# A change to a kernel

A Trainium2 kernel in raw Bass. Each change is traced through the code before it is run; then its result is given, and at the end why.

## The inputs

The reference program's inputs, by name, type and shape:

~~~text
x: float32 [2, 256, 512]
ctx_4096: float32 [2, 512, 512]
L0_xattn_x1_scale: float32 [1]
L0_xattn_x1_zp: float32 [1]
L0_xattn_x2_scale: float32 [1]
L0_xattn_x2_zp: float32 [1]
L0_ffn_c1_w: float32 [16, 512]
L0_ffn_c2_w: float32 [1792, 16]
L0_ffn_w1: float32 [1792, 512]
L0_ffn_w2t: float32 [1792, 512]
L1_xattn_Wq: float32 [512, 4096]
L1_xattn_bq: float32 [4096]
L1_xattn_Wkv: float32 [512, 2048]
L1_xattn_bkv: float32 [2048]
L1_xattn_Wo: float32 [4096, 512]
L1_xattn_bo: float32 [512]
L1_ffn_route_w: float32 [8, 512]
L1_ffn_A: float32 [8, 16, 512]
L1_ffn_Bw: float32 [8, 512, 16]
~~~

## The kernel

This version passes the check below. Parts that the changes do not touch are left out, as marked.

~~~python
from contextlib import ExitStack
import concourse.bass as bass
from concourse import mybir
ALU = mybir.AluOpType
ACT = mybir.ActivationFunctionType
AX_X = mybir.AxisListType.X
F32 = mybir.dt.float32
F32R = mybir.dt.float32r
BF16 = mybir.dt.bfloat16
P = 128
BATCH, SEQ, DIM, CTX = 2, 256, 512, 512
TOK = BATCH * SEQ
TT = TOK // P
KD = DIM // P
MT = CTX // P
INTER, BLK, RANK = 1792, 32, 16
CHUNK = 256
NCHUNK = INTER // CHUNK
CI = CHUNK // P
NHEAD, NKV, HDIM = 32, 8, 128
G = NHEAD // NKV
EXP, ER = 8, 128
EPS = 1e-5
QMAX = 255.0
CENTRE = 128.0
ROUND = 1.5 * 2.0 ** 23
SCALE = 1.0 / HDIM ** 0.5
RING = 5
UNITS = 16
def xattn_ffn_kernel(nc: bass.Bass, x_in, ctx_in, s1_in, z1_in, s2_in, z2_in, c1_in, c2_in, w1_in, w2_in,
                     wq_in, bq_in, wkv_in, bkv_in, wo_in, bo_in, route_in, a_in, bw_in, out):
    with ExitStack() as ctx:
        def sbuf(stack, name, shape, dt):
            return stack.enter_context(nc.sbuf_tensor(name, shape, dt))
        def pair(stack, name, shape):
            return (sbuf(stack, name + "_hi", shape, F32R), sbuf(stack, name + "_lo", shape, F32R))
        def sem(name):
            return ctx.enter_context(nc.semaphore(name))
        x = sbuf(ctx, "x", [P, TT, DIM], F32)
        ctxT = pair(ctx, "ctxT", [P, KD, BATCH * CTX])
        xT = pair(ctx, "xT", [P, KD, TOK])
# ... lines 42 to 48 left out
        bias_v = sbuf(ctx, "bias_v", [P, 1], F32)
# ... lines 50 to 61 left out
        neg_max = sbuf(ctx, "neg_max", [P, UNITS], F32)
        neg_bias = sbuf(ctx, "neg_bias", [P, UNITS], F32)
        exp_sum = sbuf(ctx, "exp_sum", [P, UNITS], F32)
        exp_inv = sbuf(ctx, "exp_inv", [P, UNITS], F32)
        w_raw = sbuf(ctx, "w_raw", [P, RING, 512], F32)
        wk = pair(ctx, "wk", [P, KD, HDIM])
        wv = pair(ctx, "wv", [P, KD, HDIM])
# ... lines 69 to 118 left out
        wo = pair(ctx, "wo", [P, G, DIM])
        prob = sbuf(ctx, "prob", [P, 4, CTX], F32)
        probT = [pair(ctx, f"probT{i}", [P, MT, 512]) for i in range(2)]
        o = pair(ctx, "o", [P, G, TOK])
        bank = [ctx.enter_context(nc.psum_tensor(f"bank{i}", [P, 512], F32)) for i in range(8)]
# ... lines 124 to 126 left out
        ld_w = [sem(f"ld_ring{s}") for s in range(RING)]
# ... lines 128 to 147 left out
        w_hi, w_lo = sem("w_hi"), sem("w_lo")
        proj_made, proj_hi, proj_read = sem("proj_made"), sem("proj_hi"), sem("proj_read")
        bias_set, bv_set = sem("bias_set"), sem("bv_set")
        s_made, max_made, exp_made, inv_made, prob_made = (
            sem(n) for n in ("s_made", "max_made", "exp_made", "inv_made", "prob_made"))
        nb_made = sem("nb_made")
        pT_made, pT_hi, pT_lo = sem("pT_made"), sem("pT_hi"), sem("pT_lo")
        o_made, o_hi, o_lo = sem("o_made"), sem("o_hi"), sem("o_lo")
        wo_made, wo_added = sem("wo_made"), sem("wo_added")
# ... lines 157 to 161 left out
        wq_cols = wq_in.rearrange("(k p) n -> k p n", p=P)
        wkv_cols = wkv_in.rearrange("(k p) n -> p k n", p=P)
        wo_rows = wo_in.rearrange("(g j p) d -> g j p d", j=G, p=P)
        def mm3(dst, left, right, start, stop, sl=None, sr=None):
            nc.tensor.matmul(dst, left(0), right(0), start=start, stop=False)
            nc.tensor.matmul(dst, left(0), right(1), start=False, stop=False)
            return nc.tensor.matmul(dst, left(1), right(0), start=False, stop=stop)
        block = ctx.enter_context(nc.Block())
        @block.sync
        def _(sp):
            for i, src in enumerate((s1_in, s2_in, z1_in, z2_in)):
                sp.dma_start(scal[:, i:i + 1], src.rearrange("(a n) -> a n", a=1).to_broadcast([P, 1])).then_inc(ld_scal, 16)
            sp.dma_start(x[:, :, :], x_rows).then_inc(ld_x, 16)
            for b in range(BATCH):
                sp.dma_start(ctx_raw[:, b * MT:(b + 1) * MT, :], ctx_rows[b]).then_inc(ld_ctx[b], 16)
            sp.dma_start(c2_raw[:, :, :], c2_in.rearrange("(i p) r -> p i r", p=P)).then_inc(ld_c2, 16)
            sp.wait_ge(pool_const, 1)
# ... lines 179 to 185 left out
            def weight(n, src, slot, shaped=False):
                if not isinstance(n, int) or n >= RING:
                    sp.wait_ge(w_lo, n - RING + 1)
                dst = w_raw[:, slot, :]
                if shaped:
                    dst = dst.rearrange("p (k n) -> p k n", k=KD)
                sp.dma_start(dst, src).then_inc(ld_w[slot], 16)
            def projection_weights(n0, s0, g):
                weight(n0, wkv_cols[:, :, bass.ts(g, HDIM)], s0 % RING, True)
                weight(n0 + 1, wkv_cols[:, :, bass.ds(g * HDIM + NKV * HDIM, HDIM)], (s0 + 1) % RING, True)
                for kk in range(KD):
                    weight(n0 + 2 + kk, wq_cols[kk, :, bass.ts(g, G * HDIM)], (s0 + 2 + kk) % RING)
            projection_weights(0, 0, 0)
            with sp.Fori(1, NCHUNK) as c:
# ... lines 200 to 202 left out
                sp.dma_start(w2_raw[:, :, :], w2_rows[c]).then_inc(ld_w2, 16)
            def out_weights(n0, s0, g):
                for j in range(G):
                    weight(n0 + j, wo_rows[g, j], (s0 + j) % RING)
            with sp.Fori(0, NKV - 1) as g:
                out_weights(6 + 10 * g, 6, g)
                projection_weights(10 + 10 * g, 10, g + 1)
            out_weights(6 + 10 * (NKV - 1), 6, NKV - 1)
            sp.wait_ge(proj_made, 10 * NKV)
            sp.dma_start(a_raw[:, :], a_in.rearrange("e r d -> (e r) d")).then_inc(ld_last, 16)
            sp.dma_start(r_raw[:, :], route_in).then_inc(ld_last, 16)
# ... lines 214 to 221 left out
        def _(pool):
# ... lines 223 to 228 left out
            nc.gpsimd.iota(desc[:, :, :], pattern=[[0, 16], [-1, BLK]], base=BLK, channel_multiplier=0,
                           allow_small_or_imprecise_dtypes=True).then_inc(pool_const, 1)
            nc.gpsimd.iota(desc8[:, :, :], pattern=[[0, TT], [-1, EXP]], base=EXP, channel_multiplier=0,
                           allow_small_or_imprecise_dtypes=True).then_inc(pool_const, 1)
            pool.wait_ge(pool_const, 3)
            nc.gpsimd.tensor_copy(ident_b[:, :], ident[:, :]).then_inc(pool_const, 1)
            def low_half(n, slot_count, slot, dst_hi, dst_lo, shaped=False):
                pool.wait_ge(w_hi, n + 1)
                src = w_raw[:, slot, :]
                if shaped:
                    src = src.rearrange("p (k n) -> p k n", k=KD)
                nc.gpsimd.tensor_tensor(dst_lo, src, dst_hi, ALU.subtract).then_inc(w_lo, 1)
            def projection_low(n0, s0):
                low_half(n0, None, s0 % RING, wk[0][:, :, :], wk[1][:, :, :], True)
                low_half(n0 + 1, None, (s0 + 1) % RING, wv[0][:, :, :], wv[1][:, :, :], True)
                for kk in range(KD):
                    low_half(n0 + 2 + kk, None, (s0 + 2 + kk) % RING, wq[0][:, kk, :], wq[1][:, kk, :])
            projection_low(0, 0)
            with pool.Fori(0, NCHUNK) as c:
                pool.wait_ge(w2_hi, c + 1)
                nc.gpsimd.tensor_tensor(w2[1][:, :, :], w2_raw[:, :, :], w2[0][:, :, :], ALU.subtract).then_inc(w2_lo, 1)
            def normalise(g, u):
                pool.wait_ge(inv_made, UNITS * g + u + 1)
                nc.gpsimd.tensor_tensor(prob[:, u % 4, :], prob[:, u % 4, :], exp_inv[:, u:u + 1].to_broadcast([P, CTX]),
                                        ALU.mult).then_inc(prob_made, 1)
            def group(g, last):
                n0 = 6 + 10 * g
                for u in range(UNITS):
                    normalise(g, u)
                    if 2 <= u < 6:
                        j = u - 2
                        low_half(n0 + j, None, (6 + j) % RING, wo[0][:, j, :], wo[1][:, j, :])
                    if last:
                        continue
                    if u == 6:
                        low_half(n0 + 4, None, 10 % RING, wk[0][:, :, :], wk[1][:, :, :], True)
                    if u == 7:
                        low_half(n0 + 5, None, 11 % RING, wv[0][:, :, :], wv[1][:, :, :], True)
                    if 8 <= u < 12:
                        kk = u - 8
                        low_half(n0 + 6 + kk, None, (12 + kk) % RING, wq[0][:, kk, :], wq[1][:, kk, :])
            with pool.Fori(0, NKV - 1) as g:
                group(g, False)
            group(NKV - 1, True)
        @block.tensor
        def _(pe):
# ... lines 275 to 322 left out
            def x_transposed(n):
                for kk in range(KD):
                    if kk >= 2:
                        pe.wait_ge(xT_lo, KD * n + kk - 1)
                    for t in range(TT):
                        if kk == 0:
                            pe.wait_ge(xn_made, TT * (n + 1) + t + 1)
                        ins = nc.tensor.transpose(bank[kk % 2][:, t * P:(t + 1) * P], xn[:, t, kk * P:(kk + 1) * P],
                                                  ident[:, :])
                    ins.then_inc(xT_made, 1)
# ... lines 333 to 339 left out
            def transpose_w1(c):
                pe.wait_ge(ld_w1, 16 * (c + 1))
                for part in range(2):
                    if not isinstance(c, int) or c >= 1:
                        pe.wait_ge(h_masked, 4 * c - 1 + part)
                    for kk in range(2):
                        for i in range(CI):
                            ins = nc.tensor.transpose(bank[1 + part][:, kk * CHUNK + i * P:kk * CHUNK + (i + 1) * P],
                                                      w1_raw[:, i, (2 * part + kk) * P:(2 * part + kk + 1) * P], ident[:, :])
                    ins.then_inc(w1T_made, 1)
            def inter(c, half):
                if half == 1:
                    pe.wait_ge(oh_step, 10 * c + 5)
                elif not isinstance(c, int) or c >= 1:
                    pe.wait_ge(oh_step, 10 * c)
                for t in range(2 * half, 2 * half + 2):
                    ins = nc.tensor.matmul(bank[0][:, (t % 2) * CHUNK:(t % 2 + 1) * CHUNK], t_stack[:, t * P:(t + 1) * P],
                                           c2_stack[:, bass.ts(c, CHUNK)], start=True, stop=True)
                ins.then_inc(inter_made, 1)
            def transpose_h(c, t):
                pe.wait_ge(h_masked, 4 * c + t + 1)
                if t >= 1:
                    pe.wait_ge(hT_lo, 4 * c + t)
                for i in range(CI):
                    ins = nc.tensor.transpose(bank[3][:, i * P:(i + 1) * P], h[:, t % 2, i * P:(i + 1) * P], ident[:, :])
                ins.then_inc(hT_made, 1)
            def down(c, t, first, last):
                pe.wait_ge(hT_lo, 4 * c + t + 1)
                for i in range(CI):
                    ins = mm3(bank[4 + t][:, :], lambda s: hT[s][:, i, t * P:(t + 1) * P], lambda s: w2[s][:, i, :],
                              first and i == 0, last and i == CI - 1)
                ins.then_inc(y_made, 1)
            def chunk(c, first, last):
                pe.wait_ge(w1T_lo, 2 * (c + 1))
                for t in range(TT):
                    if t >= 2:
                        pe.wait_ge(h_masked, 4 * c + t - 1)
                    for kk in range(KD):
                        ins = mm3(bank[1 + t % 2][:, 0:CHUNK], lambda s: xT[s][:, kk, t * P:(t + 1) * P],
                                  lambda s: w1T[s][:, kk, :], kk == 0, kk == KD - 1)
                    ins.then_inc(h_made, 1)
                    if t >= 1:
                        transpose_h(c, t - 1)
                if not last:
                    transpose_w1(c + 1)
                    inter(c + 1, 0)
                pe.wait_ge(w2_lo, c + 1)
                down(c, 0, first, last)
                transpose_h(c, 3)
                down(c, 1, first, last)
                if not last:
                    inter(c + 1, 1)
                down(c, 2, first, last)
                down(c, 3, first, last)
# ... lines 394 to 399 left out
            with pe.Fori(1, NCHUNK - 1) as c:
                chunk(c, False, False)
            chunk(NCHUNK - 1, False, True)
            def project(idx, base, wo_base, out_ap, left, right, first_set):
                if idx >= 2:
                    pe.wait_ge(proj_read, base + idx - 1)
                else:
                    pe.wait_ge(wo_added, wo_base + 3 + idx)
                for kk in range(KD):
                    ins = mm3(out_ap, lambda s: left(s, kk), lambda s: right(s, kk), kk == 0, kk == KD - 1)
                ins.then_inc(proj_made, 1)
            def project_k(b, base, wb):
                project(b, base, wb, bank[6 + b][:, :], lambda s, kk: wk[s][:, kk, :],
                        lambda s, kk: ctxT[s][:, kk, b * CTX:(b + 1) * CTX], False)
            def project_vT(b, base, wb):
                project(2 + b, base, wb, bank[6 + b][:, :], lambda s, kk: wv[s][:, kk, :],
                        lambda s, kk: ctxT[s][:, kk, b * CTX:(b + 1) * CTX], False)
            def project_q(head, base, wb):
                idx = 4 if head == 0 else 6 + head
                project(idx, base, wb, bank[6 + idx % 2][:, :], lambda s, kk: wq[s][:, kk, head * HDIM:(head + 1) * HDIM],
                        lambda s, kk: xT[s][:, kk, :], False)
            def transpose_v(b, base):
                pe.wait_ge(proj_read, base + 4 + b)
                for m in range(MT):
                    ins = nc.tensor.transpose(bank[6 + (5 + b) % 2][:, m * P:(m + 1) * P],
                                              vT[:, b * CTX + m * P:b * CTX + (m + 1) * P], ident[:, :])
                ins.then_inc(proj_made, 1)
            def weights_ready(n):
                pe.wait_ge(w_lo, n)
            weights_ready(2)
            project_k(0, 0, 1)
            project_k(1, 0, 0)
            project_vT(0, 0, 0)
            project_vT(1, 0, 0)
            x_transposed(1)
            weights_ready(6)
            pe.wait_ge(xT_lo, 2 * KD)
            project_q(0, 0, 0)
            transpose_v(0, 0)
            transpose_v(1, 0)
            for head in range(1, G):
                project_q(head, 0, 0)
            def scores(g, u):
                quad, j = u // 4, u % 4
                b, head, lt = quad // 2, 2 * (quad % 2) + j // 2, j % 2
                if lt == 0 and b == 0:
                    pe.wait_ge(proj_read, 10 * g + (5 if head == 0 else 7 + head))
                if u >= 2:
                    pe.wait_ge(exp_made, UNITS * g + u - 1)
                at = b * SEQ + lt * P
                mm3(bank[u % 2][:, :], lambda s: q[s][:, head, at:at + P], lambda s: k[s][:, b * CTX:(b + 1) * CTX],
                    True, True).then_inc(s_made, 1)
            def transpose_p(g, u):
                pe.wait_ge(prob_made, UNITS * g + u + 1)
                if u >= 2:
                    pe.wait_ge(pT_lo, UNITS * g + u - 1)
                for m in range(MT):
                    ins = nc.tensor.transpose(bank[2 + u % 2][:, m * P:(m + 1) * P], prob[:, u % 4, m * P:(m + 1) * P],
                                              ident[:, :])
                ins.then_inc(pT_made, 1)
            def values(g, quad):
                b = quad // 2
                pe.wait_ge(pT_lo, UNITS * g + 4 * quad + 4)
                if quad >= 1:
                    pe.wait_ge(o_lo, 4 * g + quad)
                for m in range(MT):
                    ins = mm3(bank[4][:, :], lambda s: v[s][:, b * MT + m, :], lambda s: probT[quad % 2][s][:, m, :],
                              m == 0, m == MT - 1)
                ins.then_inc(o_made, 1)
            def output(g, t, last):
                pe.wait_ge(o_lo, 4 * g + 4)
                if t < 2:
                    pe.wait_ge(proj_read, 10 * NKV if last else 10 * g + 19 + t)
                else:
                    pe.wait_ge(wo_added, 4 * g + 4 + t - 1)
                for j in range(G):
                    ins = mm3(bank[6 + t % 2][:, :], lambda s: o[s][:, j, t * P:(t + 1) * P], lambda s: wo[s][:, j, :],
                              j == 0, j == G - 1)
                ins.then_inc(wo_made, 1)
            def group(g, last):
                base, wb = 10 * g + 10, 4 * g
                for u in range(UNITS):
                    scores(g, u)
                    if u >= 3:
                        transpose_p(g, u - 3)
                    if u >= 7 and u % 4 == 3:
                        values(g, (u - 7) // 4)
                transpose_p(g, 13)
                if not last:
                    weights_ready(16 + 10 * g)
                    project_k(0, base, wb)
                transpose_p(g, 14)
                transpose_p(g, 15)
                if not last:
                    project_k(1, base, wb)
                values(g, 3)
                if not last:
                    project_vT(0, base, wb)
                    project_vT(1, base, wb)
                    project_q(0, base, wb)
                    transpose_v(0, base)
                    transpose_v(1, base)
                    for head in range(1, G):
                        project_q(head, base, wb)
                else:
                    weights_ready(10 + 10 * g)
                for t in range(TT):
                    output(g, t, last)
            with pe.Fori(0, NKV - 1) as g:
# ... lines 509 to 546 left out
        def _(act):
            def root(n):
                act.wait_ge(var_made, n + 1)
                nc.scalar.activation(ln_b[:, :], ln_a[:, :], ACT.Sqrt).then_inc(sqrt_made, 1)
            root(0)
            act.wait_ge(c1T_made, 1)
            nc.scalar.copy(c1T[0][:, :, :].rearrange("p k n -> p (k n)"), bank[2][:, :]).then_inc(c1T_hi, 1)
            for b4 in range(4):
                at, n = 512 * b4, min(512, INTER - 512 * b4)
                act.wait_ge(c2_made, b4 + 1)
                nc.scalar.copy(c2_stack[:, at:at + n], bank[3 + b4][:, 0:n]).then_inc(c2_hi, 1)
            act.wait_ge(bias_made, 1)
            nc.scalar.copy(bias_all[:, :], bank[7][:, 0:48]).then_inc(bias_read, 1)
            for t in range(TT):
                act.wait_ge(xq_made, t + 1)
                nc.scalar.copy(xqT[:, :, t * P:(t + 1) * P],
                               bank[t % 2][:, 0:256].bitcast(BF16).rearrange("p (k n) -> p k n", k=KD)).then_inc(xqT_read, 1)
            root(1)
            for n in range(2 * KD):
                act.wait_ge(ctxT_made, n + 1)
                b, kk = n // KD, n % KD
                nc.scalar.copy(ctxT[0][:, kk, b * CTX:(b + 1) * CTX], bank[n % 2][:, :]).then_inc(ctxT_hi, 1)
            def x_high(n):
                for kk in range(KD):
                    act.wait_ge(xT_made, KD * n + kk + 1)
                    nc.scalar.copy(xT[0][:, kk, :], bank[kk % 2][:, :]).then_inc(xT_hi, 1)
            x_high(0)
            act.wait_ge(t_made, 1)
            nc.scalar.copy(t_stack[:, :], bank[2][:, :]).then_inc(t_hi, 1)
            def w1_high(c):
                for part in range(2):
                    act.wait_ge(w1T_made, 2 * c + part + 1)
                    nc.scalar.copy(w1T[0][:, 2 * part:2 * part + 2, :],
                                   bank[1 + part][:, :].rearrange("p (k n) -> p k n", k=2)).then_inc(w1T_hi, 1)
            def h_high(c, t):
                act.wait_ge(hT_made, 4 * c + t + 1)
                nc.scalar.copy(hT[0][:, :, t * P:(t + 1) * P],
                               bank[3][:, 0:CHUNK].rearrange("p (i n) -> p i n", i=CI)).then_inc(hT_hi, 1)
            def chunk(c, last):
                for t in range(TT - 1):
                    h_high(c, t)
                if not last:
                    w1_high(c + 1)
                h_high(c, TT - 1)
# ... lines 591 to 594 left out
            def k_high(s, b):
                if b == 0:
                    act.wait_ge(bias_set, 2 * s + 2)
                act.wait_ge(proj_made, 10 * s + b + 1)
                nc.scalar.activation(k[0][:, b * CTX:(b + 1) * CTX], bank[6 + b][:, :], ACT.Identity,
                                     bias=bias_k[:, 0:1]).then_inc(proj_hi, 1)
            def q_high(s, head):
                idx = 4 if head == 0 else 6 + head
                act.wait_ge(proj_made, 10 * s + idx + 1)
                nc.scalar.activation(q[0][:, head, :], bank[6 + idx % 2][:, :], ACT.Identity,
                                     bias=bias_q[:, head:head + 1]).then_inc(proj_hi, 1)
            def v_high(s, b):
                act.wait_ge(proj_made, 10 * s + 6 + b)
                nc.scalar.copy(v[0][:, b * MT:(b + 1) * MT, :],
                               bank[6 + (5 + b) % 2][:, :].rearrange("p (m d) -> p m d", m=MT)).then_inc(proj_hi, 1)
            k_high(0, 0)
            k_high(0, 1)
# ... lines 612 to 617 left out
                q_high(0, head)
            def exponentials(g, u):
                act.wait_ge(max_made, UNITS * g + u + 1)
                nc.scalar.activation(prob[:, u % 4, :], bank[u % 2][:, :], ACT.Exp, bias=neg_bias[:, u:u + 1],
                                     scale=SCALE, accum_out=exp_sum[:, u:u + 1]).then_inc(exp_made, 1)
            def p_high(g, u):
                quad, j = u // 4, u % 4
                if quad >= 2 and j == 0:
                    act.wait_ge(o_made, 4 * g + quad - 1)
                act.wait_ge(pT_made, UNITS * g + u + 1)
                nc.scalar.copy(probT[quad % 2][0][:, :, j * P:(j + 1) * P],
                               bank[2 + u % 2][:, :].rearrange("p (m n) -> p m n", m=MT)).then_inc(pT_hi, 1)
            def o_high(g, quad):
                b, hp = quad // 2, quad % 2
                if quad == 0:
                    act.wait_ge(bv_set, g + 1)
                act.wait_ge(o_made, 4 * g + quad + 1)
                nc.scalar.activation(o[0][:, 2 * hp:2 * hp + 2, b * SEQ:(b + 1) * SEQ],
                                     bank[4][:, :].rearrange("p (h n) -> p h n", h=2), ACT.Identity,
                                     bias=bias_v[:, 0:1]).then_inc(o_hi, 1)
            def group(g, last):
                for u in range(UNITS):
                    if u >= 3:
                        p_high(g, u - 3)
                    exponentials(g, u)
                    if u in (9, 13):
                        o_high(g, (u - 9) // 4)
                p_high(g, 13)
                o_high(g, 2)
                if not last:
                    k_high(g + 1, 0)
                p_high(g, 14)
                p_high(g, 15)
                if not last:
                    k_high(g + 1, 1)
                o_high(g, 3)
                if not last:
                    q_high(g + 1, 0)
                    v_high(g + 1, 0)
                    v_high(g + 1, 1)
                    for head in range(1, G):
                        q_high(g + 1, head)
# ... lines 660 to 676 left out
        def _(dve):
            steps = [0]
            def link(ins):
                steps[0] += 1
                ins.then_inc(dve_step, 1)
                dve.wait_ge(dve_step, steps[0])
            def note(ins):
                steps[0] += 1
                ins.then_inc(dve_step, 1)
            def noted():
                dve.wait_ge(dve_step, steps[0])
# ... lines 688 to 718 left out
            def quantise(work, to, scale, zero):
                link(nc.vector.tensor_scalar(work, work, scale, zero, ALU.mult, ALU.add))
                link(nc.vector.tensor_scalar(work, work, 0.0, QMAX, ALU.max, ALU.min))
                return nc.vector.tensor_scalar(to, work, ROUND, ROUND + CENTRE, ALU.add, ALU.subtract)
# ... lines 723 to 767 left out
            for n in range(2 * KD):
                b, kk = n // KD, n % KD
                dve.wait_ge(ctxT_hi, n + 1)
                nc.vector.tensor_tensor(ctxT[1][:, kk, b * CTX:(b + 1) * CTX], bank[n % 2][:, :],
                                        ctxT[0][:, kk, b * CTX:(b + 1) * CTX], ALU.subtract).then_inc(ctxT_lo, 1)
            def x_low(n):
                for kk in range(KD):
                    dve.wait_ge(xT_hi, KD * n + kk + 1)
                    nc.vector.tensor_tensor(xT[1][:, kk, :], bank[kk % 2][:, :], xT[0][:, kk, :], ALU.subtract)\
                        .then_inc(xT_lo, 1)
            x_low(0)
            def weight_high(n, slot_turn, slot, dst, shaped=False):
                dve.wait_ge(ld_w[slot], 16 * slot_turn)
                src = w_raw[:, slot, :]
                if shaped:
                    src = src.rearrange("p (k n) -> p k n", k=KD)
                nc.vector.tensor_copy(dst, src).then_inc(w_hi, 1)
            weight_high(0, 1, 0, wk[0][:, :, :], True)
            weight_high(1, 1, 1, wv[0][:, :, :], True)
            for kk in range(3):
                weight_high(2 + kk, 1, 2 + kk, wq[0][:, kk, :])
            dve.wait_ge(t_hi, 1)
            nc.vector.scalar_tensor_tensor(t_stack[:, :], t_stack[:, :], neg_lo_t[:, 0:1], bank[2][:, :],
                                           ALU.mult, ALU.add).then_inc(t_lo, 1)
            def w1_low(c):
                for part in range(2):
                    dve.wait_ge(w1T_hi, 2 * c + part + 1)
                    nc.vector.tensor_tensor(w1T[1][:, 2 * part:2 * part + 2, :],
                                            bank[1 + part][:, :].rearrange("p (k n) -> p k n", k=2),
                                            w1T[0][:, 2 * part:2 * part + 2, :], ALU.subtract).then_inc(w1T_lo, 1)
            def first_maxima(c, half):
                s0 = 10 * c + 5 * half
                scores = bank[0][:, :].rearrange("p (n j) -> p n j", j=BLK)
                dve.wait_ge(inter_made, 2 * c + half + 1)
                nc.vector.tensor_reduce(oh_max[:, :], scores, AX_X, ALU.max).then_inc(oh_step, 1)
                dve.wait_ge(oh_step, s0 + 1)
                nc.vector.tensor_tensor(oh_eq[:, :, :], scores, oh_max[:, :].unsqueeze(2).to_broadcast([P, 16, BLK]),
                                        ALU.is_equal).then_inc(oh_step, 1)
                dve.wait_ge(oh_step, s0 + 2)
                nc.vector.tensor_tensor(oh_key[:, :, :], oh_eq[:, :, :], desc[:, :, :], ALU.mult).then_inc(oh_step, 1)
                dve.wait_ge(oh_step, s0 + 3)
                nc.vector.tensor_reduce(oh_first[:, :], oh_key[:, :, :], AX_X, ALU.max).then_inc(oh_step, 1)
                dve.wait_ge(oh_step, s0 + 4)
                nc.vector.tensor_tensor(one_hot[:, 2 * half:2 * half + 2, :].rearrange("p t (n j) -> p (t n) j", j=BLK),
                                        oh_key[:, :, :], oh_first[:, :].unsqueeze(2).to_broadcast([P, 16, BLK]),
                                        ALU.is_equal).then_inc(oh_step, 1)
            def mask(c, t):
                dve.wait_ge(h_made, 4 * c + t + 1)
                if t >= 2:
                    dve.wait_ge(hT_made, 4 * c + t - 1)
                nc.vector.scalar_tensor_tensor(h[:, t % 2, :], bank[1 + t % 2][:, 0:CHUNK], 0.0, one_hot[:, t, :],
                                               ALU.max, ALU.mult).then_inc(h_masked, 1)
            def h_low(c, t):
                dve.wait_ge(hT_hi, 4 * c + t + 1)
                nc.vector.tensor_tensor(hT[1][:, :, t * P:(t + 1) * P],
                                        bank[3][:, 0:CHUNK].rearrange("p (i n) -> p i n", i=CI),
                                        hT[0][:, :, t * P:(t + 1) * P], ALU.subtract).then_inc(hT_lo, 1)
            def chunk(c, first, last):
                dve.wait_ge(oh_step, 10 * c + 10)
                mask(c, 0)
                if not first:
                    dve.wait_ge(y_made, 4 * c)
                dve.wait_ge(ld_w2, 16 * (c + 1))
                nc.vector.tensor_copy(w2[0][:, :, :], w2_raw[:, :, :]).then_inc(w2_hi, 1)
                mask(c, 1)
                h_low(c, 0)
                mask(c, 2)
                h_low(c, 1)
                mask(c, 3)
                h_low(c, 2)
                if not last:
                    w1_low(c + 1)
                    first_maxima(c + 1, 0)
                h_low(c, 3)
                if not last:
                    first_maxima(c + 1, 1)
            w1_low(0)
            first_maxima(0, 0)
            first_maxima(0, 1)
            weight_high(5, 2, 0, wq[0][:, 3, :])
            chunk(0, True, False)
            with dve.Fori(1, NCHUNK - 1) as c:
                chunk(c, False, False)
            chunk(NCHUNK - 1, False, True)
            for t in range(TT):
                dve.wait_ge(y_made, 4 * (NCHUNK - 1) + t + 1)
                nc.vector.tensor_tensor(x[:, t, :], bank[4 + t][:, :], x[:, t, :], ALU.add).then_inc(wo_added, 1)
            def set_biases(s):
                nc.vector.tensor_copy(bias_q[:, :], bias_all[:, bass.ds(G * s, G)]).then_inc(bias_set, 1)
                nc.vector.tensor_copy(bias_k[:, :], bias_all[:, bass.ds(NHEAD + s, 1)]).then_inc(bias_set, 1)
            def k_low(s, b):
                if b == 0:
                    dve.wait_ge(bias_set, 2 * s + 2)
                dve.wait_ge(proj_hi, 8 * s + b + 1)
                nc.vector.scalar_tensor_tensor(k[1][:, b * CTX:(b + 1) * CTX], bank[6 + b][:, :], bias_k[:, 0:1],
                                               k[0][:, b * CTX:(b + 1) * CTX], ALU.add, ALU.subtract).then_inc(proj_read, 1)
            def vT_copy(s, b):
                dve.wait_ge(proj_made, 10 * s + 3 + b)
                nc.vector.tensor_copy(vT[:, b * CTX:(b + 1) * CTX], bank[6 + b][:, :]).then_inc(proj_read, 1)
            def q_low(s, head):
                idx = 4 if head == 0 else 6 + head
                dve.wait_ge(proj_hi, 8 * s + (3 if head == 0 else 5 + head))
                nc.vector.scalar_tensor_tensor(q[1][:, head, :], bank[6 + idx % 2][:, :], bias_q[:, head:head + 1],
                                               q[0][:, head, :], ALU.add, ALU.subtract).then_inc(proj_read, 1)
            def v_low(s, b):
                dve.wait_ge(proj_hi, 8 * s + 4 + b)
                nc.vector.tensor_tensor(v[1][:, b * MT:(b + 1) * MT, :],
                                        bank[6 + (5 + b) % 2][:, :].rearrange("p (m d) -> p m d", m=MT),
                                        v[0][:, b * MT:(b + 1) * MT, :], ALU.subtract).then_inc(proj_read, 1)
# ... lines 877 to 893 left out
                q_low(0, head)
            def row_max(g, u):
                dve.wait_ge(s_made, UNITS * g + u + 1)
                nc.vector.tensor_reduce(neg_max[:, u:u + 1], bank[u % 2][:, :], AX_X, ALU.max, negate=True).then_inc(nb_made, 1)
                dve.wait_ge(nb_made, UNITS * g + u + 1)
                nc.vector.tensor_scalar(neg_bias[:, u:u + 1], neg_max[:, u:u + 1], SCALE, None, ALU.mult).then_inc(max_made, 1)
            def inverse(g, u):
                dve.wait_ge(exp_made, UNITS * g + u + 1)
                nc.vector.reciprocal(exp_inv[:, u:u + 1], exp_sum[:, u:u + 1]).then_inc(inv_made, 1)
            def p_low(g, u):
                quad, j = u // 4, u % 4
                dve.wait_ge(pT_hi, UNITS * g + u + 1)
                nc.vector.tensor_tensor(probT[quad % 2][1][:, :, j * P:(j + 1) * P],
                                        bank[2 + u % 2][:, :].rearrange("p (m n) -> p m n", m=MT),
                                        probT[quad % 2][0][:, :, j * P:(j + 1) * P], ALU.subtract).then_inc(pT_lo, 1)
            def o_low(g, quad):
                b, hp = quad // 2, quad % 2
                if quad == 0:
                    dve.wait_ge(bv_set, g + 1)
                dve.wait_ge(o_hi, 4 * g + quad + 1)
                at = (slice(None), slice(2 * hp, 2 * hp + 2), slice(b * SEQ, (b + 1) * SEQ))
                nc.vector.scalar_tensor_tensor(o[1][at], bank[4][:, :].rearrange("p (h n) -> p h n", h=2), bias_v[:, 0:1],
                                               o[0][at], ALU.add, ALU.subtract).then_inc(o_lo, 1)
            def group(g, last):
                nc.vector.tensor_copy(bias_v[:, :], bias_all[:, bass.ds(NHEAD + NKV + g, 1)]).then_inc(bv_set, 1)
                n0 = 6 + 10 * g
                for u in range(UNITS):
                    row_max(g, u)
                    if u >= 1:
                        inverse(g, u - 1)
                    if u >= 3:
                        p_low(g, u - 3)
                    if u in (9, 13):
                        o_low(g, (u - 9) // 4)
                    i = u - 1
                    if 0 <= i < (4 if last else 10):
                        dst = (wo[0][:, i, :] if i < 4 else wk[0][:, :, :] if i == 4 else wv[0][:, :, :] if i == 5
                               else wq[0][:, i - 6, :])
                        weight_high(n0 + i, 2 * g + (6 + i) // RING + 1, (6 + i) % RING, dst, i in (4, 5))
                inverse(g, 15)
                p_low(g, 13)
                o_low(g, 2)
                if not last:
                    set_biases(g + 1)
                    k_low(g + 1, 0)
                p_low(g, 14)
                p_low(g, 15)
                if not last:
                    k_low(g + 1, 1)
                o_low(g, 3)
                if not last:
                    vT_copy(g + 1, 0)
                    vT_copy(g + 1, 1)
                    q_low(g + 1, 0)
                    v_low(g + 1, 0)
                    v_low(g + 1, 1)
                    for head in range(1, G):
                        q_low(g + 1, head)
                for t in range(TT):
                    dve.wait_ge(wo_added, 4 * g + t + 1)
                    dve.wait_ge(wo_made, 4 * g + t + 1)
                    nc.vector.tensor_tensor(x[:, t, :], bank[6 + t % 2][:, :], x[:, t, :], ALU.add).then_inc(wo_added, 1)
# ... lines 956 to 983 left out
_INS = ["x", "ctx_4096", "L0_xattn_x1_scale", "L0_xattn_x1_zp", "L0_xattn_x2_scale", "L0_xattn_x2_zp", "L0_ffn_c1_w",
        "L0_ffn_c2_w", "L0_ffn_w1", "L0_ffn_w2t", "L1_xattn_Wq", "L1_xattn_bq", "L1_xattn_Wkv", "L1_xattn_bkv",
        "L1_xattn_Wo", "L1_xattn_bo", "L1_ffn_route_w", "L1_ffn_A", "L1_ffn_Bw"]
_OUTS = [((BATCH, SEQ, DIM), "float32")]
def kernel(**inputs):
# ... lines 989 to 994 left out
    for name in _INS:
        a = _np.ascontiguousarray(inputs[name])
        arrays[f"in_{name}_dram"] = a
        args.append(nc.dram_tensor(f"in_{name}_dram", a.shape, _mybir.dt.from_np(a.dtype), kind="ExternalInput").ap())
    for i, (shape, dtype) in enumerate(_OUTS):
        dt = _mybir.dt.from_np(_np.dtype(dtype))
        args.append(nc.dram_tensor(f"out_{i}_dram", shape, dt, kind="ExternalOutput").ap())
# ... lines 1002 to 1006 left out
~~~

## The check

Each version is built for the chip and then run in the instruction-level simulator with its race detector on. The run must end, and the outputs must be finite and agree with the reference within bounds. A version can fail by a data race, a semaphore race, a deadlock, NaN or inf, wrong values, a read of memory that it has not written, or a refusal by the build. The simulator fills memory that was never written with NaN and refuses most reads of bytes that still belong to an earlier tile.

## Change 1, to the kernel above

~~~diff
--- before.py
+++ after.py
@@ -162,6 +162,10 @@
         wq_cols = wq_in.rearrange("(k p) n -> k p n", p=P)
         wkv_cols = wkv_in.rearrange("(k p) n -> p k n", p=P)
         wo_rows = wo_in.rearrange("(g j p) d -> g j p d", j=G, p=P)
+        def s_bank(u):
+            return bank[(0, 1, 6, 7)[u % 4]][:, :]
+        def o_bank(quad):
+            return bank[4 + quad % 2][:, :]
         def mm3(dst, left, right, start, stop, sl=None, sr=None):
             nc.tensor.matmul(dst, left(0), right(0), start=start, stop=False)
             nc.tensor.matmul(dst, left(0), right(1), start=False, stop=False)
@@ -205,8 +209,8 @@
                 for j in range(G):
                     weight(n0 + j, wo_rows[g, j], (s0 + j) % RING)
             with sp.Fori(0, NKV - 1) as g:
-                out_weights(6 + 10 * g, 6, g)
-                projection_weights(10 + 10 * g, 10, g + 1)
+                projection_weights(6 + 10 * g, 6, g + 1)
+                out_weights(12 + 10 * g, 12, g)
             out_weights(6 + 10 * (NKV - 1), 6, NKV - 1)
             sp.wait_ge(proj_made, 10 * NKV)
             sp.dma_start(a_raw[:, :], a_in.rearrange("e r d -> (e r) d")).then_inc(ld_last, 16)
@@ -232,17 +236,17 @@
                            allow_small_or_imprecise_dtypes=True).then_inc(pool_const, 1)
             pool.wait_ge(pool_const, 3)
             nc.gpsimd.tensor_copy(ident_b[:, :], ident[:, :]).then_inc(pool_const, 1)
-            def low_half(n, slot_count, slot, dst_hi, dst_lo, shaped=False):
+            def low_half(n, slot, dst_hi, dst_lo, shaped=False):
                 pool.wait_ge(w_hi, n + 1)
                 src = w_raw[:, slot, :]
                 if shaped:
                     src = src.rearrange("p (k n) -> p k n", k=KD)
                 nc.gpsimd.tensor_tensor(dst_lo, src, dst_hi, ALU.subtract).then_inc(w_lo, 1)
             def projection_low(n0, s0):
-                low_half(n0, None, s0 % RING, wk[0][:, :, :], wk[1][:, :, :], True)
-                low_half(n0 + 1, None, (s0 + 1) % RING, wv[0][:, :, :], wv[1][:, :, :], True)
+                low_half(n0, s0 % RING, wk[0][:, :, :], wk[1][:, :, :], True)
+                low_half(n0 + 1, (s0 + 1) % RING, wv[0][:, :, :], wv[1][:, :, :], True)
                 for kk in range(KD):
-                    low_half(n0 + 2 + kk, None, (s0 + 2 + kk) % RING, wq[0][:, kk, :], wq[1][:, kk, :])
+                    low_half(n0 + 2 + kk, (s0 + 2 + kk) % RING, wq[0][:, kk, :], wq[1][:, kk, :])
             projection_low(0, 0)
             with pool.Fori(0, NCHUNK) as c:
                 pool.wait_ge(w2_hi, c + 1)
@@ -252,21 +256,13 @@
                 nc.gpsimd.tensor_tensor(prob[:, u % 4, :], prob[:, u % 4, :], exp_inv[:, u:u + 1].to_broadcast([P, CTX]),
                                         ALU.mult).then_inc(prob_made, 1)
             def group(g, last):
-                n0 = 6 + 10 * g
+                if not last:
+                    projection_low(6 + 10 * g, 6)
                 for u in range(UNITS):
                     normalise(g, u)
-                    if 2 <= u < 6:
-                        j = u - 2
-                        low_half(n0 + j, None, (6 + j) % RING, wo[0][:, j, :], wo[1][:, j, :])
-                    if last:
-                        continue
-                    if u == 6:
-                        low_half(n0 + 4, None, 10 % RING, wk[0][:, :, :], wk[1][:, :, :], True)
-                    if u == 7:
-                        low_half(n0 + 5, None, 11 % RING, wv[0][:, :, :], wv[1][:, :, :], True)
-                    if 8 <= u < 12:
-                        kk = u - 8
-                        low_half(n0 + 6 + kk, None, (12 + kk) % RING, wq[0][:, kk, :], wq[1][:, kk, :])
+                at = 6 if last else 12
+                for j in range(G):
+                    low_half(at + 10 * g + j, (at + j) % RING, wo[0][:, j, :], wo[1][:, j, :])
             with pool.Fori(0, NKV - 1) as g:
                 group(g, False)
             group(NKV - 1, True)
@@ -400,24 +396,26 @@
             with pe.Fori(1, NCHUNK - 1) as c:
                 chunk(c, False, False)
             chunk(NCHUNK - 1, False, True)
-            def project(idx, base, wo_base, out_ap, left, right, first_set):
+            def project(idx, base, g, out_ap, left, right):
                 if idx >= 2:
                     pe.wait_ge(proj_read, base + idx - 1)
+                elif g is None:
+                    pe.wait_ge(wo_added, 3 + idx)
                 else:
-                    pe.wait_ge(wo_added, wo_base + 3 + idx)
+                    pe.wait_ge(exp_made, UNITS * g + 15 + idx)
                 for kk in range(KD):
                     ins = mm3(out_ap, lambda s: left(s, kk), lambda s: right(s, kk), kk == 0, kk == KD - 1)
                 ins.then_inc(proj_made, 1)
-            def project_k(b, base, wb):
-                project(b, base, wb, bank[6 + b][:, :], lambda s, kk: wk[s][:, kk, :],
-                        lambda s, kk: ctxT[s][:, kk, b * CTX:(b + 1) * CTX], False)
-            def project_vT(b, base, wb):
-                project(2 + b, base, wb, bank[6 + b][:, :], lambda s, kk: wv[s][:, kk, :],
-                        lambda s, kk: ctxT[s][:, kk, b * CTX:(b + 1) * CTX], False)
-            def project_q(head, base, wb):
+            def project_k(b, base, g):
+                project(b, base, g, bank[6 + b][:, :], lambda s, kk: wk[s][:, kk, :],
+                        lambda s, kk: ctxT[s][:, kk, b * CTX:(b + 1) * CTX])
+            def project_vT(b, base, g):
+                project(2 + b, base, g, bank[6 + b][:, :], lambda s, kk: wv[s][:, kk, :],
+                        lambda s, kk: ctxT[s][:, kk, b * CTX:(b + 1) * CTX])
+            def project_q(head, base, g):
                 idx = 4 if head == 0 else 6 + head
-                project(idx, base, wb, bank[6 + idx % 2][:, :], lambda s, kk: wq[s][:, kk, head * HDIM:(head + 1) * HDIM],
-                        lambda s, kk: xT[s][:, kk, :], False)
+                project(idx, base, g, bank[6 + idx % 2][:, :], lambda s, kk: wq[s][:, kk, head * HDIM:(head + 1) * HDIM],
+                        lambda s, kk: xT[s][:, kk, :])
             def transpose_v(b, base):
                 pe.wait_ge(proj_read, base + 4 + b)
                 for m in range(MT):
@@ -427,27 +425,30 @@
             def weights_ready(n):
                 pe.wait_ge(w_lo, n)
             weights_ready(2)
-            project_k(0, 0, 1)
-            project_k(1, 0, 0)
-            project_vT(0, 0, 0)
-            project_vT(1, 0, 0)
+            project_k(0, 0, None)
+            project_k(1, 0, None)
+            project_vT(0, 0, None)
+            project_vT(1, 0, None)
             x_transposed(1)
             weights_ready(6)
             pe.wait_ge(xT_lo, 2 * KD)
-            project_q(0, 0, 0)
+            project_q(0, 0, None)
             transpose_v(0, 0)
             transpose_v(1, 0)
             for head in range(1, G):
-                project_q(head, 0, 0)
+                project_q(head, 0, None)
             def scores(g, u):
                 quad, j = u // 4, u % 4
                 b, head, lt = quad // 2, 2 * (quad % 2) + j // 2, j % 2
                 if lt == 0 and b == 0:
                     pe.wait_ge(proj_read, 10 * g + (5 if head == 0 else 7 + head))
-                if u >= 2:
-                    pe.wait_ge(exp_made, UNITS * g + u - 1)
+                if u >= 4:
+                    pe.wait_ge(exp_made, UNITS * g + u - 3)
+                elif u >= 2:
+                    pe.wait_ge(wo_added, 4 * g + 1 + u)
+                    pe.wait_ge(proj_read, 10 * g + 7 + u)
                 at = b * SEQ + lt * P
-                mm3(bank[u % 2][:, :], lambda s: q[s][:, head, at:at + P], lambda s: k[s][:, b * CTX:(b + 1) * CTX],
+                mm3(s_bank(u), lambda s: q[s][:, head, at:at + P], lambda s: k[s][:, b * CTX:(b + 1) * CTX],
                     True, True).then_inc(s_made, 1)
             def transpose_p(g, u):
                 pe.wait_ge(prob_made, UNITS * g + u + 1)
@@ -460,10 +461,10 @@
             def values(g, quad):
                 b = quad // 2
                 pe.wait_ge(pT_lo, UNITS * g + 4 * quad + 4)
-                if quad >= 1:
-                    pe.wait_ge(o_lo, 4 * g + quad)
+                if quad >= 2:
+                    pe.wait_ge(o_lo, 4 * g + quad - 1)
                 for m in range(MT):
-                    ins = mm3(bank[4][:, :], lambda s: v[s][:, b * MT + m, :], lambda s: probT[quad % 2][s][:, m, :],
+                    ins = mm3(o_bank(quad), lambda s: v[s][:, b * MT + m, :], lambda s: probT[quad % 2][s][:, m, :],
                               m == 0, m == MT - 1)
                 ins.then_inc(o_made, 1)
             def output(g, t, last):
@@ -477,7 +478,7 @@
                               j == 0, j == G - 1)
                 ins.then_inc(wo_made, 1)
             def group(g, last):
-                base, wb = 10 * g + 10, 4 * g
+                base = 10 * g + 10
                 for u in range(UNITS):
                     scores(g, u)
                     if u >= 3:
@@ -486,23 +487,22 @@
                         values(g, (u - 7) // 4)
                 transpose_p(g, 13)
                 if not last:
-                    weights_ready(16 + 10 * g)
-                    project_k(0, base, wb)
+                    weights_ready(12 + 10 * g)
+                    project_k(0, base, g)
                 transpose_p(g, 14)
                 transpose_p(g, 15)
                 if not last:
-                    project_k(1, base, wb)
+                    project_k(1, base, g)
                 values(g, 3)
                 if not last:
-                    project_vT(0, base, wb)
-                    project_vT(1, base, wb)
-                    project_q(0, base, wb)
+                    project_vT(0, base, g)
+                    project_vT(1, base, g)
+                    project_q(0, base, g)
                     transpose_v(0, base)
                     transpose_v(1, base)
                     for head in range(1, G):
-                        project_q(head, base, wb)
-                else:
-                    weights_ready(10 + 10 * g)
+                        project_q(head, base, g)
+                weights_ready((10 if last else 16) + 10 * g)
                 for t in range(TT):
                     output(g, t, last)
             with pe.Fori(0, NKV - 1) as g:
@@ -548,6 +548,16 @@
             def root(n):
                 act.wait_ge(var_made, n + 1)
                 nc.scalar.activation(ln_b[:, :], ln_a[:, :], ACT.Sqrt).then_inc(sqrt_made, 1)
+            def weight_high(turn, slot, dst, shaped=False):
+                act.wait_ge(ld_w[slot], 16 * turn)
+                src = w_raw[:, slot, :]
+                if shaped:
+                    src = src.rearrange("p (k n) -> p k n", k=KD)
+                nc.scalar.copy(dst, src).then_inc(w_hi, 1)
+            def projection_high(turns, s0):
+                for i in range(6):
+                    dst = wk[0][:, :, :] if i == 0 else wv[0][:, :, :] if i == 1 else wq[0][:, i - 2, :]
+                    weight_high(turns + (s0 + i) // RING + 1, (s0 + i) % RING, dst, i < 2)
             root(0)
             act.wait_ge(c1T_made, 1)
             nc.scalar.copy(c1T[0][:, :, :].rearrange("p k n -> p (k n)"), bank[2][:, :]).then_inc(c1T_hi, 1)
@@ -561,6 +571,7 @@
                 act.wait_ge(xq_made, t + 1)
                 nc.scalar.copy(xqT[:, :, t * P:(t + 1) * P],
                                bank[t % 2][:, 0:256].bitcast(BF16).rearrange("p (k n) -> p k n", k=KD)).then_inc(xqT_read, 1)
+            projection_high(0, 0)
             root(1)
             for n in range(2 * KD):
                 act.wait_ge(ctxT_made, n + 1)
@@ -618,7 +629,7 @@
                 q_high(0, head)
             def exponentials(g, u):
                 act.wait_ge(max_made, UNITS * g + u + 1)
-                nc.scalar.activation(prob[:, u % 4, :], bank[u % 2][:, :], ACT.Exp, bias=neg_bias[:, u:u + 1],
+                nc.scalar.activation(prob[:, u % 4, :], s_bank(u), ACT.Exp, bias=neg_bias[:, u:u + 1],
                                      scale=SCALE, accum_out=exp_sum[:, u:u + 1]).then_inc(exp_made, 1)
             def p_high(g, u):
                 quad, j = u // 4, u % 4
@@ -633,15 +644,22 @@
                     act.wait_ge(bv_set, g + 1)
                 act.wait_ge(o_made, 4 * g + quad + 1)
                 nc.scalar.activation(o[0][:, 2 * hp:2 * hp + 2, b * SEQ:(b + 1) * SEQ],
-                                     bank[4][:, :].rearrange("p (h n) -> p h n", h=2), ACT.Identity,
+                                     o_bank(quad).rearrange("p (h n) -> p h n", h=2), ACT.Identity,
                                      bias=bias_v[:, 0:1]).then_inc(o_hi, 1)
             def group(g, last):
+                if not last:
+                    act.wait_ge(proj_made, 10 * g + 10)
+                    projection_high(2 * g, 6)
+                at = 6 if last else 12
                 for u in range(UNITS):
+                    if u in (8, 12):
+                        o_high(g, (u - 8) // 4)
                     if u >= 3:
                         p_high(g, u - 3)
                     exponentials(g, u)
-                    if u in (9, 13):
-                        o_high(g, (u - 9) // 4)
+                    if 4 <= u < 8:
+                        j = u - 4
+                        weight_high(2 * g + (at + j) // RING + 1, (at + j) % RING, wo[0][:, j, :])
                 p_high(g, 13)
                 o_high(g, 2)
                 if not last:
@@ -776,16 +794,6 @@
                     nc.vector.tensor_tensor(xT[1][:, kk, :], bank[kk % 2][:, :], xT[0][:, kk, :], ALU.subtract)\
                         .then_inc(xT_lo, 1)
             x_low(0)
-            def weight_high(n, slot_turn, slot, dst, shaped=False):
-                dve.wait_ge(ld_w[slot], 16 * slot_turn)
-                src = w_raw[:, slot, :]
-                if shaped:
-                    src = src.rearrange("p (k n) -> p k n", k=KD)
-                nc.vector.tensor_copy(dst, src).then_inc(w_hi, 1)
-            weight_high(0, 1, 0, wk[0][:, :, :], True)
-            weight_high(1, 1, 1, wv[0][:, :, :], True)
-            for kk in range(3):
-                weight_high(2 + kk, 1, 2 + kk, wq[0][:, kk, :])
             dve.wait_ge(t_hi, 1)
             nc.vector.scalar_tensor_tensor(t_stack[:, :], t_stack[:, :], neg_lo_t[:, 0:1], bank[2][:, :],
                                            ALU.mult, ALU.add).then_inc(t_lo, 1)
@@ -844,7 +852,6 @@
             w1_low(0)
             first_maxima(0, 0)
             first_maxima(0, 1)
-            weight_high(5, 2, 0, wq[0][:, 3, :])
             chunk(0, True, False)
             with dve.Fori(1, NCHUNK - 1) as c:
                 chunk(c, False, False)
@@ -894,7 +901,7 @@
                 q_low(0, head)
             def row_max(g, u):
                 dve.wait_ge(s_made, UNITS * g + u + 1)
-                nc.vector.tensor_reduce(neg_max[:, u:u + 1], bank[u % 2][:, :], AX_X, ALU.max, negate=True).then_inc(nb_made, 1)
+                nc.vector.tensor_reduce(neg_max[:, u:u + 1], s_bank(u), AX_X, ALU.max, negate=True).then_inc(nb_made, 1)
                 dve.wait_ge(nb_made, UNITS * g + u + 1)
                 nc.vector.tensor_scalar(neg_bias[:, u:u + 1], neg_max[:, u:u + 1], SCALE, None, ALU.mult).then_inc(max_made, 1)
             def inverse(g, u):
@@ -912,24 +919,18 @@
                     dve.wait_ge(bv_set, g + 1)
                 dve.wait_ge(o_hi, 4 * g + quad + 1)
                 at = (slice(None), slice(2 * hp, 2 * hp + 2), slice(b * SEQ, (b + 1) * SEQ))
-                nc.vector.scalar_tensor_tensor(o[1][at], bank[4][:, :].rearrange("p (h n) -> p h n", h=2), bias_v[:, 0:1],
+                nc.vector.scalar_tensor_tensor(o[1][at], o_bank(quad).rearrange("p (h n) -> p h n", h=2), bias_v[:, 0:1],
                                                o[0][at], ALU.add, ALU.subtract).then_inc(o_lo, 1)
             def group(g, last):
                 nc.vector.tensor_copy(bias_v[:, :], bias_all[:, bass.ds(NHEAD + NKV + g, 1)]).then_inc(bv_set, 1)
-                n0 = 6 + 10 * g
                 for u in range(UNITS):
                     row_max(g, u)
                     if u >= 1:
                         inverse(g, u - 1)
                     if u >= 3:
                         p_low(g, u - 3)
-                    if u in (9, 13):
-                        o_low(g, (u - 9) // 4)
-                    i = u - 1
-                    if 0 <= i < (4 if last else 10):
-                        dst = (wo[0][:, i, :] if i < 4 else wk[0][:, :, :] if i == 4 else wv[0][:, :, :] if i == 5
-                               else wq[0][:, i - 6, :])
-                        weight_high(n0 + i, 2 * g + (6 + i) // RING + 1, (6 + i) % RING, dst, i in (4, 5))
+                    if u in (8, 12):
+                        o_low(g, (u - 8) // 4)
                 inverse(g, 15)
                 p_low(g, 13)
                 o_low(g, 2)
~~~

### Trace

1. Hunks in order.
   - `s_bank(u)` picks banks 0, 1, 6, 7 and `o_bank(quad)` picks banks 4, 5.
   - SP loads projection weights at n = 6+10g, then `wo` at 12+10g.
   - `low_half` loses an argument. Pool runs `projection_low` at group start and the `wo` lows after all `normalise` calls.
   - `project` waits `wo_added` or `exp_made`.
   - `scores`, `values` and `weights_ready` get new waits.
   - ACT gains `weight_high` and `projection_high` (w_raw, wk, wv, wq, wo, `ld_w`, `w_hi`), and `o_high` moves to u = 8, 12.
   - DVE loses `weight_high`, and `o_low` moves to u = 8, 12.

2. Ring slots and turns. SP sends n = 6..11 to slots 1,2,3,4,0,1 and n = 12..15 to slots 2,3,4,0. ACT waits `16 * turn`.
   - n=6: 6//5+1 = 2, the second load of slot 1 (n=1, 6).
   - n=10: turn 3 of slot 0 (0, 5, 10). n=11: turn 3 of slot 1.
   - n=12: turn 3 of slot 2 (2, 7, 12). n=15: turn 4 of slot 0.
   - Middle group g=3: n=36 gives 6+2 = 8, and slot 1 has had 1, 6, ..., 36, eight loads.
   - Last group: n=76 gives 14+2 = 16, and 1, 6, ..., 76 is sixteen loads.
   
   All counts agree. `w_hi` is incremented by ACT alone in n order, and `w_lo` by Pool alone in the same order.

3. Can a DMA overwrite a slot still being read? `sp.wait_ge(w_lo, n - RING + 1)` for n=11 asks 7, which is the low half of n=6 in slot 1. Pool's subtraction of n=6 waited `w_hi >= 7`, so ACT's read is also done. Two DMAs on one `ld_w[slot]` cannot be in flight together, because ACT's wait precedes that `w_lo`.

4. Does the ring hang? At group 0 start ACT waits `proj_made >= 10`, which PE reaches before its group, then n=6. The DMA for n=6 asks `w_lo >= 2`, met in the prologue. n=10 asks 6 and n=11 asks 7. Pool enters `projection_low(6, 6)` before any `normalise`, so 7 arrives as soon as ACT posts `w_hi` 7. The `wo` loads 12..15 ask 8..11, all from that same `projection_low`, so ACT's waits at u = 4..7 do not need Pool's late `wo` lows. In the next group n=16 asks 12, and n=17 asks 13, which is the first `wo` low after `normalise(g, 15)`; nothing in that needs group g+1. For the last group n=79 asks 75, reached by group 6 (total 76). `weights_ready(80)` meets 6 + 70 + 4 = 80. No cycle.

5. The prologue: `projection_high(0, 0)` sits before `root(1)`. n=5 needs `w_lo >= 1`, and Pool's first `low_half` needs only `w_hi >= 1`. Neither needs `root(1)`. SP lines 179 to 185 and the allocation of `wq` are left out and cannot be tested; `wk` and `wv` are on the outer stack with `w_raw`. The printed lines show no circle.

6. Overwriting wk, wv, wq at group start. Their PE readers are the ten operations that increment `proj_made` per group (k, k, v, v, q, two transposes, three q). `act.wait_ge(proj_made, 10 * g + 10)` covers all of them, g=0 needing 10. Pool's writes to the low parts follow `w_hi >= 7 + 10g`, so they inherit that wait. Pool's old reads of the high parts precede the `w_lo` that PE waited for.

7. Overwriting `wo[0]` on ACT: the DVE writer had waited `wo_made` itself. Is ACT ordered after `output(g-1, 3)`? The first `weight_high` for wo follows `exponentials(g, 4)`, whose `max_made` wait is met by DVE after its `wait_ge(wo_made, 4(g-1)+4)`. The Trainium skill calls VectorE strict FIFO, and DVE cannot pass that wait. The same chain orders `o_high(g, 0)` after the old reads of `o`. For g=0 it also follows DVE's last `y_made` wait, so a reused feed-forward buffer would be finished with too.

8. Removed indirect ordering: `weights_ready(2)` used to imply DVE had finished ctxT. Now `project_k(0)` waits `wo_added >= 3`, whose increments come from DVE after all `ctxT_lo` work, and DVE had waited `ctxT_hi`. Closed. The old wait there was 4 (base 1 plus 3). Is 3 enough? Bank 6 is `bank[4 + t]` at t=2, whose add is the third increment. Bank 7 waits 4. Enough.

9. Score banks.
   - u=0,1: banks 0, 1 were last read by exp 12 and 13 of the previous group; `project_k(0)` waited 15. For g=0, `xT_lo >= 2 * KD` frees them.
   - u=2: bank 6, last output t=2 is `wo_added` 4g+3, the printed wait. The last projection there is q2, the ninth `proj_read`; the wait is 10g+9.
   - u=3: bank 7, waits 4g+4 and 10g+10, the tenth being q3.
   - u=4 asks `exp_made` 1, u=9 asks 6, u=15 asks 12: each is exp(u-4).
   
   The row maximum of each unit precedes its exp through `max_made`, so two readers never meet on a bank either.

10. Projections after scores: bank 6 last holds u=14, and `UNITS * g + 15` covers it; bank 7 holds u=15, with wait 16g+16. ACT runs exp(15) before `p_high(g, 13)`, and PE has already issued scores(15) and transpose_p(12), so this wait ends.

11. Last group outputs. `output(7, 0)` waits only `proj_read >= 80` for bank 6, now last used by scores u=14, with bank 7 by u=15. Is this a race? PE first passes `values(7, 3)`, which waits `pT_lo >= 16g + 16`. That needs transpose_p(15), `prob_made`, `inv_made`, hence exp(15). In-order ACT work puts exp(14) before it. Both readers are done.

12. Value banks. values(2) writes bank 4 after `o_lo >= 4g+1` (quad 0), values(3) bank 5 after 4g+2 (quad 1). The next group's first uses follow `output`'s `o_lo >= 4g+4`; the feed-forward use of banks 4, 5 ended before `wo_added >= 4`. Hang check: o_high(0) at ACT u=8 needs values(0), issued at PE u=7, needing pT_lo 4 from DVE u=6. o_high(1) at u=12 needs values(1) at PE u=11 and pT_lo 8 from DVE u=10. DVE o_low(0) at u=8 follows p_low(5), and ACT issues o_high(0) before p_high(5). values(2) at u=15 needs o_lo 1, made at DVE u=8. All advance.

13. `prob[:, u % 4]` and probT. `p_high(u-3)` still precedes `exponentials(u)`, so transpose_p(u-4) is finished before the slot is rewritten. p_high(8) at u=11 waits `o_made >= 4g+1`, reachable from PE u=7. Next-group probT writes follow `o_high(g, 3)`.

14. Operands: `nc.scalar.copy` reads F32 SBUF and writes F32R SBUF, legal for ScalarE, and Pool still subtracts that exact high part from the source, so the pair sums as before. No tensor is added, so space is unchanged.

15. Forecast: no fault found. The riskiest new access is the last group's `output` into banks 6 and 7 after scores, closed by `pe.wait_ge(pT_lo, UNITS * g + 4 * quad + 4)` in `values(g, 3)`. What remains is the unprinted prologue and allocation lines, so a pass is expected.

Verdict before the run: it passes the check (chance of passing: 86 in 100).

### Result

The version passed the check.

## Why change 1 passed

A near version failed with a data race:

~~~text
PsumBankConflict: PSUM bank conflict (core 0): Activation READ(bank6) and the earlier PE WRITE(bank6) both use PSUM bank 6, partitions 0-31, and nothing orders them: the earlier instruction is PE instruction #890 and engine Activation is only synchronized with PE instructions through #871.
Prior Instruction I-1092 :  PE Matmult wait:S[wo_added]>=R[PE_tmp_1089] out=[dt.float32@bank6_set:[[512, 128], [1, 512]]] in=[dt.float32r@k_hi_set:[[1024, 128], [1, 512]], dt.float32r@q_hi_set+512:[[2048, 128], [1, 128]]] start_tensor_calc=True stop_tensor_calc=False tile_size=(128, 128) tile_position=(0, 0) 
[cut]
~~~

From that version to this one:

~~~diff
--- before.py
+++ after.py
@@ -447,4 +447,5 @@
                 elif u >= 2:
                     pe.wait_ge(wo_added, 4 * g + 1 + u)
+                    pe.wait_ge(proj_read, 10 * g + 7 + u)
                 at = b * SEQ + lt * P
                 mm3(s_bank(u), lambda s: q[s][:, head, at:at + P], lambda s: k[s][:, b * CTX:(b + 1) * CTX],
~~~

The easiest place to break is the first use of bank 6 for scores, at u=2. `s_bank` sends u=2 to bank 6 and u=3 to bank 7, where the last projections also land. In `proj_read` order, q1 is the 8th read, q2 (bank 6) the 9th and q3 (bank 7) the 10th. Before u=2 the older wait for head 1 asks only 10g+8. The added `pe.wait_ge(proj_read, 10 * g + 7 + u)` asks 10g+9 at u=2 and 10g+10 at u=3, and `q_low` itself follows `q_high` through `proj_hi`.

The near version lacks that line. Its message names a PE matmul waiting on `wo_added`, reading `k_hi` and `q_hi+512` (head 1) and writing bank 6: `scores` at u=2. Activation's read of bank 6 is likely `q_high(0, 2)`. For g=0, `wo_added` at 3 shows only the feed-forward adds. In later groups `output` t=0 and t=1 had already waited `10 * g + 19 + t` of the group before, which are the same two counts, so the gap is at g=0.

The rule, from message and the Trainium skill's PSUM page: two engines on one bank and quadrant must be ordered.

On a chip. No chip run of this version is shown, and a pass in the simulator leaves that open.

The trace in hindsight. The forecast was right. Step 9 decided it: it gave the wait before u=2 as 10g+9 and named q2 as the last projection in bank 6, and before u=3 as 10g+10 with q3. The near version's message confirms that this wait carries the order. Step 6 is loose in one detail: of the ten operations that increment `proj_made`, the two transposes read `vT` and not `wk`, `wv` or `wq`, so only eight are readers; the wait for all ten still covers them. Step 15 named the last group's `output` into banks 6 and 7 as the riskiest access; the near run shows a break at the first scores in bank 6 instead. Step 5 rested on left-out prologue and allocation lines; the pass settles those doubts for the simulator, as it does the ring and value-bank hang questions of steps 4 and 12.

To carry over. When score tiles are rotated into PSUM banks that projections also use, check before the first write of each bank that a wait covers the last projection read there, in the first group as well, where no earlier output wait gives that order.
